# A change to a kernel

A Trainium2 kernel in raw Bass. Each change is traced through the code before it is run; then its result is given, and at the end why.

## The inputs

The reference program's inputs, by name, type and shape:

~~~text
x: float32 [4, 256, 256]
ctx_1024: float32 [4, 4096, 256]
mask_Bx1xSxS2_if1: int32 [4, 1, 256, 4096]
L0_xattn_Wv: float32 [16, 16]
L0_xattn_Wk: float32 [16, 16]
L0_xattn_Wq: float32 [16, 16]
L0_xattn_Wo: float32 [256, 256]
L0_xattn_bo: float32 [256]
L0_attn_Wq: float32 [256, 256]
L0_attn_bq: float32 [256]
L0_attn_Wk: float32 [256, 256]
L0_attn_bk: float32 [256]
L0_attn_Wv: float32 [256, 256]
L0_attn_bv: float32 [256]
L0_attn_Wo: float32 [256, 256]
L0_attn_bo: float32 [256]
L0_ffn_Wg: float32 [256, 8]
L0_ffn_We: float32 [256, 256]
L0_ffn_be: float32 [256]
L1_xattn_w_q: float32 [256, 256]
L1_xattn_w_k: float32 [256, 256]
L1_xattn_w_v: float32 [256, 256]
L1_attn_norm_w: float32 [256]
L1_attn_norm_b: float32 [256]
L1_attn_fwd_in_proj_w: float32 [512, 128]
L1_attn_fwd_conv_w: float32 [256, 1, 4]
L1_attn_fwd_conv_b: float32 [256]
L1_attn_fwd_x_proj_w: float32 [40, 256]
L1_attn_fwd_dt_proj_w: float32 [256, 8]
L1_attn_fwd_dt_proj_b: float32 [256]
L1_attn_fwd_A_log: float32 [256, 16]
L1_attn_fwd_D: float32 [256]
L1_attn_fwd_out_proj_w: float32 [128, 256]
L1_attn_bwd_in_proj_w: float32 [512, 128]
L1_attn_bwd_conv_w: float32 [256, 1, 4]
L1_attn_bwd_conv_b: float32 [256]
L1_attn_bwd_x_proj_w: float32 [40, 256]
L1_attn_bwd_dt_proj_w: float32 [256, 8]
L1_attn_bwd_dt_proj_b: float32 [256]
L1_attn_bwd_A_log: float32 [256, 16]
L1_attn_bwd_D: float32 [256]
L1_attn_bwd_out_proj_w: float32 [128, 256]
L1_ffn_tile_sigs: float32 [8, 256]
L1_ffn_W: float32 [8, 256, 256]
L1_ffn_b: float32 [8, 256]
~~~

## The kernel

This version passes the check below. Parts that the changes do not touch are left out, as marked.

~~~python
from contextlib import ExitStack
import concourse.bass as bass
from concourse import mybir
ALU = mybir.AluOpType
ACT = mybir.ActivationFunctionType
AX = mybir.AxisListType
F32 = mybir.dt.float32
BF16 = mybir.dt.bfloat16
I32 = mybir.dt.int32
U32 = mybir.dt.uint32
P = 128
B, S, E, SK = 4, 256, 256, 4096
# ... lines 13 to 33 left out
class Chain:
    def __init__(self, eng, sem):
        self.eng, self.sem, self.n = eng, sem, 0
    def hold(self):
        self.n += 1
        self.eng.sem_inc(self.sem, 1)
    def restart(self):
        self.hold()
# ... lines 42 to 57 left out
    def sem(name):
        sems.append(nc.alloc_semaphore(f"{stage}_{name}"))
        return sems[-1]
    return ctx, sb, sem
class Norm:
    def __init__(self, sb, sem, banks, turned=True):
# ... lines 64 to 98 left out
def prepare(nc, a, X, ps, ident, identb, W2, qmax, qscratch):
    ctx, sb, sem = scope(nc, "prepare")
    with ctx:
# ... lines 102 to 115 left out
        q_stored, dve_step, pool_step = sem("q_stored"), sem("dve_step"), sem("pool_step")
# ... lines 117 to 167 left out
        def _(dve):
            step = Chain(dve, dve_step)
# ... lines 170 to 192 left out
def cross_attention(nc, a, X, ps, ident, identb, W2, qmax, qscratch):
    ctx, sb, sem = scope(nc, "cross")
    with ctx:
# ... lines 196 to 228 left out
        passed = [sem(f"passed_{e}") for e in ("act", "pe", "sp", "pool")]
        dve_step, ones_ready = sem("dve_step"), sem("ones_ready")
# ... lines 231 to 239 left out
        def _(sp):
            sp.dma_start(stage[:], a["ctxT"][0]).then_inc(ctx_loaded, 16)
            with sp.Fori(0, B) as b:
                with sp.Fori(0, C) as c:
                    i = b * C + c
                    sp.wait_ge(kparts_ready, i + 1)
                    sp.sem_inc(passed[2], 1)
# ... lines 247 to 259 left out
        def _(pool):
# ... lines 261 to 268 left out
            def decide(i):
# ... lines 270 to 275 left out
                step.hold()
# ... lines 277 to 281 left out
            with pool.Fori(0, B * C) as i:
# ... lines 283 to 288 left out
                pool.sem_inc(passed[3], 1)
# ... lines 290 to 292 left out
        def _(act):
# ... lines 294 to 307 left out
            with act.Fori(0, B * C) as i:
                act.wait_ge(general_ready, i + 1)
                act.sem_inc(passed[0], 1)
# ... lines 311 to 335 left out
        def _(pe):
            def turn(n, i):
# ... lines 338 to 348 left out
            def project(i, c):
                pe.wait_ge(headsT_ready, i + 1)
                pe.sem_inc(passed[1], 1)
# ... lines 352 to 377 left out
            def general_half(b2, i, c):
                pe.wait_ge(ones_ready, GC * HG)
                with pe.If(i > 0):
                    turn(i * GC - 1, i - 1)
                    turn_heads(i - 1)
                    project(i - 1, 1 - c)
                for g in range(GC):
# ... lines 385 to 429 left out
                    if g < GC - 1:
                        turn(n, i)
            def plain_half(i, c):
# ... lines 433 to 435 left out
                for m in range(GC * KT + 2):
# ... lines 437 to 442 left out
                    if m == TURN:
                        with pe.If(i > 0):
                            turn(n - 1, i - 1)
# ... lines 446 to 453 left out
                    if m > KT and k == TURN:
                        turn(n + g - 1, i)
# ... lines 456 to 460 left out
            with pe.Fori(0, B // 2) as bb:
                with pe.Fori(0, 2) as b2:
                    with pe.Fori(0, C) as c:
                        i = (bb * 2 + b2) * C + c
                        pe.wait_ge(general_ready, i + 1)
                        pe.sem_inc(passed[1], 1)
# ... lines 467 to 472 left out
            turn(B * H // HG - 1, B * C - 1)
# ... lines 474 to 476 left out
        def _(dve):
            step = Chain(dve, dve_step)
# ... lines 479 to 484 left out
            def place_mask(tile, piece, n):
                dve.wait_ge(mask_loaded, (n + 1) * 16)
                step.hold()
# ... lines 488 to 510 left out
            def add(i, tile):
                dve.wait_ge(proj_ready, i + 1)
                step.hold()
# ... lines 514 to 530 left out
            def maxima_of(n, way):
                step.hold()
# ... lines 533 to 536 left out
                with dve.Else():
                    dve.sem_inc(natural_reduced, NAT)
                    dve.sem_inc(shift_ready, 1)
                    dve.sem_inc(dve_step, used)
            for i in range(GC):
                dve.memset(values[i][:], 1.0).then_inc(dve_step, 1)
            dve.memset(bounds[:, 2:3], 0.0).then_inc(dve_step, 1)
# ... lines 544 to 549 left out
            dve.wait_ge(dve_step, 3)
# ... lines 551 to 561 left out
            with dve.Fori(0, B // 2) as bb:
                with dve.Fori(0, 2) as b2:
                    with dve.Fori(0, C) as c:
# ... lines 565 to 569 left out
                        step.hold()
                        way = dve.value_load(general[0:1, 0:1])
                        dve.sem_inc(way_read, 1)
                        with dve.If(i > 0):
                            divide(n - 1, GC - 1)
                            add(i - 1, (b + c + B - 1) % B * T)
                            step.restart()
                        with dve.Else():
                            step.restart()
                        place_values(n + 1, 1)
                        maxima_of(n, way)
                        step.restart()
                        with dve.If(i < B * C - 1):
                            largest_key(i + 1)
                            dve.wait_ge(stack_loaded[1], (i + 1) * (16 * PER))
                            step.hold()
                            split()
                            step.restart()
                        with dve.Else():
                            step.restart()
                        divide(n, 0)
                        dve.wait_ge(heads_ready, n + 2)
                        step.restart()
                        with dve.If(b < B - 1):
                            for piece in range(PIECES):
                                place_mask((1 - b2) * T + c, piece, (T + i) * PIECES + piece)
                            step.restart()
                        with dve.Else():
                            step.restart()
                        dve.sem_inc(bounds_ready, 1)
                        with dve.If(i < B * C - 1):
                            place_values(n + 2, 0)
                            step.restart()
                        with dve.Else():
                            step.restart()
                        maxima_of(n + 1, way)
            divide(B * H // HG - 1, GC - 1)
            add(B * C - 1, ROWS - T)
            dve.wait_ge(x_added, B * C + 1)
def self_attention(nc, a, X, ps, ident):
    ctx, sb, sem = scope(nc, "self")
    with ctx:
        wqT = sb("wqT", [P, C, HG, HG, 32])
        wkT = sb("wkT", [P, C, HG, HG, 32])
        wvT = sb("wvT", [P, C, E])
        woT = sb("woT", [P, C, E])
        bq = sb("bq", [P, HG])
        bk = sb("bk", [P, HG])
        bv = sb("bv", [P, E])
        bo = sb("bo", [P, E])
        stats = sb("stats", [P, T, 6])
        mv = sb("mv", [P, T, 2])
        ve = sb("ve", [P, T])
        rstd = sb("rstd", [P, T])
        mhalf = sb("mhalf", [P, T])
        xn = sb("xn", [P, T, E])
        xnT = sb("xnT", [P, C, S])
        NG = H // HG
        qT = sb("qT", [P, 2 * NG, S])
        kT = sb("kT", [P, 2 * NG, S])
        v = sb("v", [P, 2 * T, H, VP])
        qg = sb("qg", [P, 2, S])
        kg = sb("kg", [P, 2, HG, S])
        s = sb("s", [P, 2, 2, S])
        top = sb("top", [P, 2, TOPK // 8, 8])
        work = sb("work", [P, 2, S])
        nmax = sb("nmax", [P, 2])
        e = sb("e", [P, 2, S])
        pm = sb("pm", [P, 2, S])
        pT = sb("pT", [P, 2, T, P])
        sums = sb("sums", [P, T, HG, VP])
        recip = sb("recip", [P, T, HG])
        ao = sb("ao", [P, T, E])
        aoT = sb("aoT", [P, C, S])
        w_loaded, w_zeroed, mhalf_ready = sem("w_loaded"), sem("w_zeroed"), sem("mhalf_ready")
        var_ready, rstd_ready, xn_ready = sem("var_ready"), sem("rstd_ready"), sem("xn_ready")
        xn_turned, xnT_ready = sem("xn_turned"), sem("xnT_ready")
        qk_made, qk_copied, v_made, v_ready = sem("qk_made"), sem("qk_copied"), sem("v_made"), sem("v_ready")
        kg_ready, scores_made, scores_copied = sem("kg_ready"), sem("scores_made"), sem("scores_copied")
        first_max, scores_read = sem("first_max"), sem("scores_read")
        nmax_ready, e_ready, pm_ready, pm_turned = sem("nmax_ready"), sem("e_ready"), sem("pm_ready"), sem("pm_turned")
        pT_ready, pv_done, sums_copied, heads_ready = sem("pT_ready"), sem("pv_done"), sem("sums_copied"), sem("heads_ready")
        ao_turned, aoT_ready, proj_ready, x_added = sem("ao_turned"), sem("aoT_ready"), sem("proj_ready"), sem("x_added")
        dve_step, pool_step = sem("dve_step"), sem("pool_step")
        passed = [sem(f"passed_{e}") for e in ("act", "pe", "pool")]
        GP = HG * T // 2
        NP = NG * GP
        pair = lambda q: ps[:, q % 2, :]
        turn, made, qk, vals, turned_x, wide = (ps[:, i, :] for i in range(2, 8))
        made = made[:, 0:T * HG * VP].rearrange("p (t j v) -> p t j v", t=T, j=HG)
        where = lambda q: (q // GP, 2 * (q % GP // T), q % T)
        NORM, TURN_X, QK, V = 2, 3, 4, 8
        TURN_AO, PROJECT, ADD = 2, 3, 4
        block = ctx.enter_context(nc.Block())
        @block.sync
        def _(sp):
            sp.wait_ge(w_zeroed, 4)
            for w, name in ((wqT, "wq1T"), (wkT, "wk1T")):
                for c in range(C):
                    sp.dma_start(w[:, c, :, :, 0:D].rearrange("p g j d -> p (g j) d"),
                                 a[name][c * P:(c + 1) * P, :].rearrange("p (h d) -> p h d", d=D)).then_inc(w_loaded, 16)
            for w, name in ((bv, "bv1"), (bo, "bo1")):
                sp.dma_start(w[:], a[name].partition_broadcast(P)).then_inc(w_loaded, 16)
            for w, name in ((wvT, "wv1T"), (woT, "wo1T")):
                sp.dma_start(w[:], a[name].rearrange("(c p) n -> p c n", p=P)).then_inc(w_loaded, 16)
            for w, name in ((bq, "bq1"), (bk, "bk1")):
                for j in range(HG):
                    sp.dma_start(w[32 * j:32 * j + D, :], a[name][j]).then_inc(w_loaded, 16)
        @block.gpsimd
        def _(pool):
            step = Chain(pool, pool_step)
            def root(b):
                pool.wait_ge(var_ready, b + 1)
                pool.tensor_tensor(rstd[:], ve[:], mhalf[:], ALU.pow).then_inc(rstd_ready, 1)
            for w in (wqT, wkT, bq, bk):
                pool.memset(w[:], 0.0).then_inc(w_zeroed, 1)
            pool.memset(mhalf[:], -0.5).then_inc(mhalf_ready, 1)
            pool.memset(kg[:], 0.0).then_inc(mhalf_ready, 1)
            pool.wait_ge(mhalf_ready, 2)
            root(0)
            with pool.Fori(0, B) as b:
                for g in range(NG):
                    if g == NG - 1:
                        with pool.If(b < B - 1):
                            root(b + 1)
                    n = b * NG + g
                    pool.wait_ge(qk_copied, 2 * n + 3)
                    pool.wait_ge(scores_made, n * GP + 1)
                    step.restart()
                    step(pool.tensor_copy(qg[:, g % 2], row_tile(qT, b % 2 * NG + g)))
                    for j in range(HG):
                        rows = slice(32 * j, 32 * j + 32)
                        step(pool.tensor_copy(kg[rows, g % 2, j, :], kT[rows, bass.ds(b % 2 * NG + g, 1), :].rearrange("p a q -> p (a q)")))
                    pool.sem_inc(kg_ready, 1)
        @block.scalar
        def _(act):
            def take_x(b):
                act.wait_ge(xn_turned, b + 1)
                act.copy(xnT[:], turned_x.rearrange("p (c s) -> p c s", c=C)).then_inc(xnT_ready, 1)
            def take_qk(b, par, g):
                act.wait_ge(qk_made, b * NG + g + 1)
                act.sem_inc(passed[0], 1)
                act.activation(row_tile(qT, par * NG + g), qk[:, 0:S], ACT.Identity, bias=bq[:, g:g + 1]).then_inc(qk_copied, 1)
                act.activation(row_tile(kT, par * NG + g), qk[:, S:2 * S], ACT.Identity, bias=bk[:, g:g + 1]).then_inc(qk_copied, 1)
            def take_scores(r, q):
                act.wait_ge(scores_made, r + GP + 2)
                act.wait_ge(scores_read, r + 1)
                act.copy(s[:, q % 2].rearrange("p j k -> p (j k)"), pair(q)).then_inc(scores_copied, 1)
            act.sem_inc(pT_ready, 1)
            act.sem_inc(qk_copied, 1)
            act.sem_inc(scores_copied, 2)
            act.sem_inc(sums_copied, 1)
            take_x(0)
            act.wait_ge(w_loaded, 256)
            for g in range(NG):
                take_qk(0, 0, g)
            for q in range(2):
                take_scores(q, q)
            with act.Fori(0, B) as b:
                for q in range(NP):
                    r = b * NP + q
                    act.wait_ge(first_max, r + 1)
                    act.mul(nmax[:], top[:, :, 0, 0], -0.25).then_inc(nmax_ready, 1)
                    act.wait_ge(nmax_ready, r + 1)
                    act.wait_ge(pm_ready, 2 * r + 2)
                    for j in range(2):
                        act.activation(e[:, j], s[:, q % 2, j], ACT.Exp, scale=0.25, bias=nmax[:, j:j + 1]).then_inc(e_ready, 1)
                    act.wait_ge(e_ready, 2 * r + 2)
                    if q + 2 < NP:
                        take_scores(r + 2, q)
                    else:
                        act.sem_inc(passed[0], 1)
# ... lines 742 to 755 left out
                    act.copy(pT[:].rearrange("p j t q -> p (j t q)"), turn).then_inc(pT_ready, 1)
# ... lines 757 to 763 left out
        def _(pe):
# ... lines 765 to 816 left out
            with pe.Fori(0, B) as b:
                for q in range(NP):
                    g, j0, t = where(q)
                    r = b * NP + q
                    if q + 2 < NP:
                        scores(r + 2, b * NG + (q + 2) // GP, q + 2)
                    else:
                        with pe.If(b < B - 1):
                            scores(r + 2, b * NG + NG, q + 2 - NP)
                    if q == TURN_X:
                        with pe.If(b < B - 1):
                            turn_x(b + 1)
                    if QK <= q < QK + NG:
                        with pe.If(b < B - 1):
                            make_qk(b + 1, q - QK)
                    if q == TURN_AO:
                        with pe.If(b > 0):
                            turn_ao(b - 1)
                    if q == PROJECT:
                        with pe.If(b > 0):
                            project(b - 1)
                    if q == V:
                        with pe.If(b < B - 1):
                            make_v(b + 1)
                    pe.wait_ge(pm_ready, 2 * r + 4)
                    pe.wait_ge(pT_ready, r + 1)
                    for i in range(2):
                        for k in range(T):
                            mm = pe.transpose(turn[:, (i * T + k) * P:(i * T + k + 1) * P], pm[:, i, k * P:(k + 1) * P], ident[:])
                    mm.then_inc(pm_turned, 1)
                    pe.wait_ge(pT_ready, r + 2)
                    if q == 0:
                        pe.wait_ge(v_ready, b + 2)
                    if q % GP == 0:
                        pe.wait_ge(sums_copied, b * NG + g + 1)
                    pe.sem_inc(passed[1], 1)
                    for i in range(2):
                        for k in range(T):
                            mm = pe.matmul(made[:, t, j0 + i, :], pT[:, i, k, :],
                                           v[:, bass.ds(b % 2 * T + k, 1), g * HG + j0 + i, :].rearrange("p a v -> p (a v)"),
                                           start=(k == 0), stop=(k == T - 1))
                    mm.then_inc(pv_done, 1)
            turn_ao(B - 1)
            project(B - 1)
        @block.vector
        def _(dve):
            step = Chain(dve, dve_step)
            def normalise(b, bt, first=False):
                step.restart()
                for t in range(T):
                    step(dve.bn_stats(stats[:, t], row_tile(X, bt + t)))
                    step(dve.bn_aggr(mv[:, t], stats[:, t]))
                dve.tensor_scalar(ve[:], mv[:, :, 1], EPS, None, ALU.add).then_inc(var_ready, 1)
                dve.wait_ge(rstd_ready, b + 1)
                step.hold()
                for t in range(T):
                    step(dve.tensor_scalar(xn[:, t], row_tile(X, bt + t), mv[:, t, 0:1], rstd[:, t:t + 1], ALU.subtract, ALU.mult))
                dve.sem_inc(xn_ready, 1)
                if first:
                    dve.wait_ge(w_loaded, 256)
                for t in range(T):
                    step(dve.tensor_tensor(row_tile(X, bt + t), row_tile(X, bt + t), bo[:], ALU.add))
                step.restart()
            def add_v(b, par):
                step.restart()
                dve.wait_ge(v_made, b + 1)
                step.hold()
                for t in range(T):
                    step(dve.tensor_tensor(v[:, bass.ds(par * T + t, 1), :, 0:D].rearrange("p a h d -> p (a h) d"),
                                           vals[:, t * E:(t + 1) * E].rearrange("p (h d) -> p h d", d=D),
                                           bv[:].rearrange("p (h d) -> p h d", d=D), ALU.add))
                dve.sem_inc(v_ready, 1)
                step.restart()
            def divide(n, g):
                dve.wait_ge(sums_copied, n + 2)
                step(dve.reciprocal(recip[:], sums[:, :, :, D]))
                dve.tensor_tensor(ao[:, :, g * HG * D:(g + 1) * HG * D].rearrange("p t (j d) -> p t j d", d=D), sums[:, :, :, 0:D],
                                  recip[:].unsqueeze(3).to_broadcast([P, T, HG, D]), ALU.mult).then_inc(heads_ready, 1)
            def add(b, bt):
                dve.wait_ge(proj_ready, b + 1)
                step.restart()
                for t in range(T):
                    step(dve.tensor_tensor(row_tile(X, bt + t), row_tile(X, bt + t), wide[:, t * E:(t + 1) * E], ALU.add))
                dve.sem_inc(x_added, 1)
# ... lines 901 to 907 stand in the diff
                    step.n += 1
                    ins.then_inc(dve_step, 1)
                    done[i] = step.n
                for turn in range(TOPK // 8):
                    for i in range(2):
                        if done[i]:
                            dve.wait_ge(dve_step, done[i])
                        if turn == 1 and i == 1:
# ... lines 916 to 930 stand in the diff
            dve.wait_ge(dve_step, 1)
            dve.sem_inc(scores_read, 2)
            dve.sem_inc(pm_ready, 2)
            dve.sem_inc(heads_ready, 1)
            dve.sem_inc(v_ready, 1)
            dve.sem_inc(x_added, 1)
            normalise(0, 0, first=True)
            add_v(0, 0)
            with dve.Fori(0, B) as b:
                for q in range(NP):
                    select(b * NP + q, q)
                    step.hold()
                    if q == 0:
                        with dve.If(b > 0):
                            step.restart()
                            divide(b * NG - 1, NG - 1)
                            step.restart()
                        with dve.Else():
                            step.restart()
                    elif q % GP == 0:
                        if q == GP:
                            dve.wait_ge(ao_turned, b + 1)
                            step.hold()
                        divide(b * NG + q // GP - 1, q // GP - 1)
                    if q == NORM:
                        with dve.If(b < B - 1):
                            normalise(b + 1, (b + 1) % B * T)
                        with dve.Else():
                            step.restart()
                    if q == ADD:
                        with dve.If(b > 0):
                            add(b - 1, (b + B - 1) % B * T)
                        with dve.Else():
                            step.restart()
                    if q == V + 1:
                        with dve.If(b < B - 1):
                            add_v(b + 1, (b + 1) % 2)
                        with dve.Else():
                            step.restart()
            step.restart()
            divide(B * NG - 1, NG - 1)
            add(B - 1, ROWS - T)
def argmax_rows(dve, sem, lg, best, idx, idxf, oh, count):
    for r in range(ROWS):
        dve.max(best[:, r], lg[:, r]).then_inc(sem, 1)
    dve.wait_ge(sem, ROWS)
    for r in range(ROWS):
        dve.max_index(idx[:, r], best[:, r], lg[:, r]).then_inc(sem, 1)
    dve.wait_ge(sem, 2 * ROWS)
    dve.tensor_copy(idxf[:], idx[:, :, 0]).then_inc(sem, 1)
    dve.wait_ge(sem, 2 * ROWS + 1)
    for r in range(ROWS):
        dve.tensor_scalar(oh[:, r], count[:], idxf[:, r:r + 1], None, ALU.is_equal).then_inc(sem, 1)
    dve.wait_ge(sem, 3 * ROWS + 1)
def experts(nc, a, X, ps, ident):
    ctx, sb, sem = scope(nc, "moe")
    with ctx:
        norm = Norm(sb, sem, [ps[:, 0, :], ps[:, 1, :]])
        wg = sb("wg", [P, C, EX])
        we = sb("we", [P, C, E])
        be = sb("be", [P, E])
        count = sb("count", [P, EX])
        upto = sb("upto", [P, P])
        ones = sb("ones", [P, P])
        lg = sb("lg", [P, ROWS, EX])
        best = sb("best", [P, ROWS, 8])
        idx = sb("idx", [P, ROWS, 8], U32)
        idxf = sb("idxf", [P, ROWS])
        oh = sb("oh", [P, ROWS, EX])
        nmax = sb("nmax", [P, ROWS])
        ex = sb("ex", [P, ROWS, EX])
        den = sb("den", [P, ROWS])
        gate = sb("gate", [P, ROWS])
        place = sb("place", [P, ROWS, EX])
        rank = sb("rank", [P, ROWS])
        keep = sb("keep", [P, ROWS])
        hb = sb("hb", [P, ROWS, E])
        loaded, consts, consts2 = sem("loaded"), sem("consts"), sem("consts2")
        lg_made, h_made, nmax_ready, den_ready = sem("lg_made"), sem("h_made"), sem("nmax_ready"), sem("den_ready")
        best_found, oh_ready, place_made = sem("best_found"), sem("oh_ready"), sem("place_made")
        h_ready, x_added, dve_step = sem("h_ready"), sem("x_added"), sem("dve_step")
# ... lines 1012 to 1059 left out
        def _(dve):
            step = Chain(dve, dve_step)
# ... lines 1062 to 1084 left out
def context_attention(nc, a, X, ps, ident):
    ctx, sb, sem = scope(nc, "ctx")
    with ctx:
# ... lines 1088 to 1111 left out
        o_turned, oT_ready, proj_ready, dve_step = sem("o_turned"), sem("oT_ready"), sem("proj_ready"), sem("dve_step")
        x_added, passed = sem("x_added"), sem("passed")
        MC, WC = T * M, T * W
        slot = lambda m: ps[:, 2 * (m % 2):2 * (m % 2) + 2, :]
        turn = lambda w: ps[:, 4 + w % 2, :]
# ... lines 1117 to 1158 left out
        def _(pe):
# ... lines 1160 to 1169 left out
            with pe.Fori(0, B) as b:
                pe.wait_ge(x_added, (b + 1) * T)
                pe.sem_inc(passed, 1)
# ... lines 1173 to 1188 left out
                for t in range(T):
# ... lines 1190 to 1199 left out
                    for w in range(W):
                        pe.wait_ge(exp_ready, (b * T + t) * M + w // 2 + 1)
                        pe.wait_ge(pT_ready, n + w + 1)
                        for i in range(4):
                            k = 4 * w + i
                            mm = pe.transpose(turn(w)[:, i * P:(i + 1) * P], sc[:, t, k * P:(k + 1) * P], ident[:])
# ... lines 1206 to 1220 left out
        def _(dve):
            step = Chain(dve, dve_step)
# ... lines 1223 to 1226 left out
            with dve.Fori(0, B) as b:
# ... lines 1228 to 1237 left out
                for t in range(T):
                    for w in range(W):
# ... lines 1240 to 1242 left out
                        dve.tensor_copy(pT[:, w % 2], turn(w)).then_inc(pT_ready, 1)
# ... lines 1244 to 1249 left out
                step.hold()
# ... lines 1251 to 1258 left out
def state_space(nc, a, X, ps, ident):
    ctx, sb, sem = scope(nc, "ssm")
    with ctx:
# ... lines 1262 to 1298 left out
        act_step, dve_step, du_ready = sem("act_step"), sem("dve_step"), sem("du_ready")
# ... lines 1300 to 1466 left out
        def _(dve):
            step = Chain(dve, dve_step)
# ... lines 1469 to 1544 left out
def routed(nc, a, X, ps, ident, out):
    ctx, sb, sem = scope(nc, "ffn")
    with ctx:
# ... lines 1548 to 1563 left out
        y_made, y_used, x_added, stored, dve_step = sem("y_made"), sem("y_used"), sem("x_added"), sem("stored"), sem("dve_step")
# ... lines 1565 to 1623 left out
        def _(dve):
            step = Chain(dve, dve_step)
# ... lines 1626 to 1651 left out
def program(nc, a, out, qscratch, last=9):
    with ExitStack() as ctx:
# ... lines 1654 to 1658 left out
        ps = ctx.enter_context(nc.psum_tensor("ps", [P, 8, 512], F32))
# ... lines 1660 to 1672 left out
        stored = ctx.enter_context(nc.semaphore("stored"))
# ... lines 1674 to 1722 left out
~~~

## The check

Each version is built for the chip and then run in the instruction-level simulator with its race detector on. The run must end, and the outputs must be finite and agree with the reference within bounds. A version can fail by a data race, a semaphore race, a deadlock, NaN or inf, wrong values, a read of memory that it has not written, or a refusal by the build. The simulator fills memory that was never written with NaN and refuses most reads of bytes that still belong to an earlier tile. The race detector takes semaphore waits and drains, with what follows from them, as order. Queue order serves between TensorE's matmuls and transposes, except in the row-tile case below; on another engine it does not order a compute instruction's write after an earlier compute instruction's read, whatever the distance. It also counts as data races, when nothing orders them, two engines on one PSUM bank and 32-partition quadrant, reads included; two matmuls from different row tiles of one tiling mode into one bank and quadrant; and two Pool instructions in which different Q7 cores both read or both write the same 16 partitions, the cores being counted from each operand's start partition. A wait on an engine's compute instruction covers its earlier compute instructions. Most reads of SBUF or PSUM bytes last written under another tensor's name are refused, padding included.

## Change 1, to the kernel above

~~~diff
--- before.py
+++ after.py
@@ -901,7 +901,6 @@
                 step.restart()
             def select(r, q):
                 dve.wait_ge(scores_copied, r + 3)
-                dve.wait_ge(pm_ready, 2 * r + 2)
                 step.restart()
                 done = [0, 0]
                 def next(i, ins):
@@ -916,15 +915,18 @@
                             dve.sem_inc(scores_read, 1)
                         next(i, dve.max(top[:, i, turn], s[:, q % 2, i] if turn == 0 else work[:, i]))
                     for i in range(2):
+                        if turn == 0 and i == 0:
+                            dve.wait_ge(pm_ready, 2 * r + 2)
+                            step.hold()
                         dve.wait_ge(dve_step, done[i])
                         if turn == 0 and i == 1:
                             dve.sem_inc(first_max, 1)
                         next(i, dve.match_replace(work[:, i], top[:, i, turn], s[:, q % 2, i] if turn == 0 else work[:, i], LOW))
-                dve.wait_ge(dve_step, step.n)
                 dve.wait_ge(e_ready, 2 * r + 2)
                 dve.wait_ge(pm_turned, r + 1)
                 step.hold()
                 for i in range(2):
+                    dve.wait_ge(dve_step, done[i])
                     dve.scalar_tensor_tensor(out=pm[:, i], in0=work[:, i], scalar=LOW, in1=e[:, i], op0=ALU.is_equal, op1=ALU.mult).then_inc(pm_ready, 1)
             dve.memset(v[:], 1.0).then_inc(dve_step, 1)
             step.n = 1
~~~

### Trace

1. The hunks in order.
- Hunk 1 drops `dve.wait_ge(pm_ready, 2 * r + 2)` from the head of `select`.
- Hunk 2 puts that wait, followed by `step.hold()`, in front of the turn 0, i = 0 `match_replace`. The buffers concerned are `work`, `top` and `s`; the semaphores are `pm_ready` and `dve_step`.
- Hunk 2 also drops `dve.wait_ge(dve_step, step.n)` after the turns. It adds `dve.wait_ge(dve_step, done[i])` before each `scalar_tensor_tensor`, after the existing `step.hold()`. No shape, bank or operand changes.

2. Does moving the `pm_ready` wait expose `work`? Its readers in round r-1 are the two `scalar_tensor_tensor`, which raise `pm_ready`. The preset `dve.sem_inc(pm_ready, 2)` makes 2 at r = 0, 4 at r = 1, and 2r+2 once round r-1 is complete. The first write of `work` in round r is the turn 0 `match_replace`, after the moved wait. For r = 0, r = 1 and the last round this holds, so `work` and `pm` are covered.

3. Does the earlier `max` overwrite `top` too soon? Readers in round r-1 are `act.mul(nmax[:], top[:, :, 0, 0], ...)` and the `match_replace`s. ScalarE waits for `nmax_ready` before Exp raises `e_ready`. VectorE waited for `e_ready` at 2(r-1)+2 in round r-1, so the mul has finished. The last `match_replace`s are meant to be covered by the `done[i]` waits, which step 6 revisits. The read of `s` needs `scores_copied`, a wait that stays at the head.

4. What does `step.hold()` do to the count? The printed body is `self.n += 1` and `self.eng.sem_inc(self.sem, 1)`, with no wait inside. The Trainium skill's PSUM page states that a sequencer-only semaphore operation waits only for prior instructions to be dispatched, not completed. So this increment may land while earlier VectorE instructions are still running. The body of `restart` after its `hold()` is left out; call the count after it k.

5. Turn 0 by hand at r = 0. `next(0, max)` gives `done[0]` = k+1 and `next(1, max)` gives `done[1]` = k+2, each increment arriving on completion of its max. No wait stands between them, since `if done[i]` is false in turn 0. Then `pm_ready` >= 2 is already met by the preset, and `step.hold()` adds one, making `step.n` = k+3. The next line is `dve.wait_ge(dve_step, done[0])`, that is >= k+1. With both maxes in flight, the hold alone lifts `dve_step` from k to k+1. The wait is thus met either by the first max or by the hold, and nothing orders those increments. The following `match_replace` reads `top[:, 0, 0]`, which the max may not have written.

6. At i = 1 the wait is >= k+2. One max plus the hold make k+2, so `dve.sem_inc(first_max, 1)` may release ScalarE's read of `top` before the second max is complete. At the end of the round the same pattern recurs. The last two `match_replace`s take N-1 and N, then `step.hold()` adds one, then the waits are >= N-1 and >= N. Waits on `e_ready` and `pm_turned` come first, but `e_ready` depends on `first_max`, not on the last turn. So the final wait for N can be met by N-1 plus the hold, with `work[:, 1]` still being written. The removed `dve.wait_ge(dve_step, step.n)` had drained the chain before that hold.

7. Does a middle round close step 5? At r = 5 the wait is `pm_ready` >= 12, raised by round 4's `scalar_tensor_tensor`s. They were issued before the maxes, so their completion says nothing about the maxes. The new hold still overtakes. In-order execution on VectorE does not help either: that page's Vector companion says a same-engine read after write needs a semaphore.

8. Is there a deadlock? Each awaited total is reachable: k+1, k+2, N-1 and N are all raised by instructions issued earlier, and `pm_ready` 2r+2 by the previous round. The count and `step.n` stay equal, so no wait is starved. Operands are unchanged, so the build has nothing new to refuse.

9. Weighing. The first place met is turn 0 of the first `select`. The sequencer's increment of `dve_step` is unordered with the maxes' increments, and the wait for `done[0]` can be met by either. The data race on `top`, and later on `work`, follows from that ambiguous wait, so it ranks second. The forecast is a semaphore race, with a data race the nearest alternative.

Verdict before the run: it fails with a semaphore race (chance of passing: 10 in 100).

### Result

The version failed with a data race.

~~~text
RaceCondition: Single-core race (core 0)
READ(self_top) without proper synchronization with prior op WRITE(self_top) which is DVE instruction #232, but this READ is only synchronized with DVE instructions through #231.
Prior Instruction I-6726 : DVE Max out=[dt.float32@self_top_set:[[128, 128], [1, 8]]] in=[dt.float32@self_s_set:[[1024, 128], [1, 256]]]  update:S[self_dve_step]++1
Current Instruction I-6735 : DVE MatchReplace wait:S[self_dve_step]>=1 out=[dt.float32@self_work_set:[[512, 128], [1, 256]]] in=[dt.float32@self_top_set:[[128, 128], [1, 8]], dt.float32@self_s_set:[[1024, 128], [1, 256]]] imm_value=-3e+38  update:S[self_dve_step]++1
~~~

## Trying a fix

Step 5 found this: I-6735's wait for S[self_dve_step]>=1 can be met by the new hold, so Max #232 need not have written self_top. Step 6 has the same slip before pm. Each hold needs a full dve_step wait ahead of it; the late done[i] waits then serve nothing.

~~~diff
--- before.py
+++ after.py
@@ -917,4 +917,5 @@
                     for i in range(2):
                         if turn == 0 and i == 0:
+                            dve.wait_ge(dve_step, step.n)
                             dve.wait_ge(pm_ready, 2 * r + 2)
                             step.hold()
@@ -923,9 +924,9 @@
                             dve.sem_inc(first_max, 1)
                         next(i, dve.match_replace(work[:, i], top[:, i, turn], s[:, q % 2, i] if turn == 0 else work[:, i], LOW))
+                dve.wait_ge(dve_step, step.n)
                 dve.wait_ge(e_ready, 2 * r + 2)
                 dve.wait_ge(pm_turned, r + 1)
                 step.hold()
                 for i in range(2):
-                    dve.wait_ge(dve_step, done[i])
                     dve.scalar_tensor_tensor(out=pm[:, i], in0=work[:, i], scalar=LOW, in1=e[:, i], op0=ALU.is_equal, op1=ALU.mult).then_inc(pm_ready, 1)
             dve.memset(v[:], 1.0).then_inc(dve_step, 1)
~~~

Both holds now follow every increment counted so far, so no done[i] wait can be met by a hold in place of a max or match_replace. The pm_ready wait stays behind the first maxes, as the change wanted. The totals and step.n are unchanged. The remaining risk is the left-out body of restart, which now runs while the previous round's scalar_tensor_tensors may be in flight; without dve_step waits on them, it should not disturb them. Chance of passing: 82 in 100.

The patched version passed the check.

The run confirms the three changed lines together, not each alone, and not on a chip. They cure the fault with more order than needed: the first `match_replace` now waits for both maxes, and the restored drain makes both `scalar_tensor_tensor`s wait for both last `match_replace`s. The change's per-row waits at the end are given up; the later `pm_ready` wait stays. The forecast's risk in `restart` rested on left-out lines.

## Why change 1 failed

The rule is that a wait for a count proves an instruction's completion if the count cannot be reached without that instruction's own increment. It rests on the PSUM page, by which a sequencer increment can fire while an engine instruction is in flight, and on the VectorE page, by which a same-engine read after write needs a semaphore. Before the change no hold stood between the maxes and the `match_replace`, and `dve.wait_ge(dve_step, step.n)` drained the chain before the later hold.

A chip could be harmed (not run). The VectorE page measured that one intervening op removes staleness, and `max` i = 1 lies between the reported pair. But the same hold can also release `first_max` before the second max ends, and ScalarE then reads `top`; that cross-engine order has no other guard.

The trace in hindsight. Steps 4 to 6 hold and reach the cause; k is 0 by the message's `>=1`. Step 2 names too few readers of `work`: after turn 0 the `max` and `match_replace` read it too, but they are issued before the `scalar_tensor_tensor`s whose `pm_ready` is awaited, so its conclusion for `work` stands.

Step 9 went wrong: it ranked "a semaphore race, with a data race the nearest alternative", assuming without checking that two sources of increments on one semaphore must be what the checker reports. All of these increments come from VectorE's own stream. The passing kernel already has both maxes in flight at `dve.wait_ge(dve_step, done[i])`. What changed was that one increment, the hold, carries no completion of a max, so the certain consequence was an unguarded read of `top`.

Step 6's second faults, the early `first_max` and the early read of `work`, are absent from the patched version: there each hold comes after a wait for the full count.

To carry over. When a sequencer increment on a chain semaphore is added or moved between an engine instruction and the same engine's wait on that instruction's count, check whether the wait can then be met without that instruction's own increment; if so, and if nothing else orders the later accesses that rely on the wait, expect a data race on what the instruction writes or reads.
